# A change to a kernel

A Trainium2 kernel in Tile. Each change is traced through the code before it is run; then its result is given, and at the end why.

## The inputs

From the reference program:

~~~python
kernel_name = 'mk_cond_resid_d2_seqx_r4_6b83bc'
~~~

The reference program's inputs, by name, type and shape:

~~~text
x: float32 [16, 256, 256]
cond_8: float32 [16, 8]
L0_cond_W_up: float32 [8, 512, 256]
L0_cond_b_up: float32 [8, 512]
L0_cond_W_gate: float32 [8, 512, 256]
L0_cond_b_gate: float32 [8, 512]
L0_cond_W_down: float32 [8, 256, 512]
L0_cond_b_down: float32 [8, 256]
L1_cond_skill_gate: float32 [8, 256, 1024]
L1_cond_skill_up: float32 [8, 256, 1024]
L1_cond_skill_down: float32 [8, 1024, 256]
L1_cond_shared_gate: float32 [256, 1024]
L1_cond_shared_up: float32 [256, 1024]
L1_cond_shared_down: float32 [1024, 256]
~~~

## The kernel

This version passes the check below.

~~~python
from contextlib import ExitStack
import concourse.bass as bass
import concourse.tile as tile
from concourse import mybir
from concourse._compat import with_exitstack
F32 = mybir.dt.float32
I32 = mybir.dt.int32
AF = mybir.ActivationFunctionType
ALU = mybir.AluOpType
AX = mybir.AxisListType
FLT_MAX = 3.4028234663852886e38
B, S, D, E = 16, 256, 256, 8
H0, H1 = 512, 1024
P = 128
KD = D // P
K0 = H0 // P
KP = H1 // P // 2
NPR = B // 2
NA = 2 * B
NP2 = (NA - E) // 2
N2 = 2 * S
W0 = KD * H0
OG = W0 + 2 * K0 + KD
F0 = OG + W0
SCALE = 1.0 / 12
SPINS = 6
STEPS = (
    ("X", "A11", "B11"),
    ("Y", "A12", "B21"),
    ("X", "S2", "T2"),
    ("Q", "S1", "nT1"),
    ("X", "nS3", "nT3"),
    ("Y", "A22", "nT4"),
    ("Q", "nS4", "B22"),
)
OPENS = (True, True, False, True, False, True, False)
A_AT = {"A11": 0, "A12": 1, "A21": 2, "A22": 3}
S_AT = {"S1": 0, "S2": 1, "nS3": 2, "nS4": 3}
C11, C21, C12, C22 = range(4)
B_AT = {"B11": 0, "B21": 1, "T2": 2, "B22": 3, "nT1": 4, "nT3": 5, "nT4": 6}
UP, SINGLE_UP = 2, 8
@with_exitstack
def kernel_body(
    ctx: ExitStack,
    tc: tile.TileContext,
    x: bass.AP,
    cond: bass.AP,
    w0: bass.AP,
    w0d: bass.AP,
    wq: bass.AP,
    wd: bass.AP,
    out: bass.AP,
):
    nc = tc.nc
    SP, POOL = mybir.EngineType.SP, mybir.EngineType.Pool
    ctx.enter_context(tc.manual_schedule())
    const = ctx.enter_context(tc.tile_pool(name="const", bufs=1))
    wp = ctx.enter_context(tc.tile_pool(name="wp", bufs=2))
    work = ctx.enter_context(tc.tile_pool(name="work", bufs=2))
    dram = ctx.enter_context(tc.tile_pool(name="dram", bufs=1, space=bass.MemoryType.DRAM))
    ps = ctx.enter_context(tc.tile_pool(name="ps", bufs=2, space=bass.MemoryType.PSUM))
    x1d = dram.tile([B, P, KD, S], F32, name="x1d")
    def bank(tag, name):
        return ps.tile([P, N2], F32, tag=tag, name=name, bufs=1 if tag in "AB" else 2)
    def square(name):
        return work.tile([P, NA, NA], F32, tag="bt", name=name, bufs=7)
    lg = const.tile([P, B, E], F32, name="lg")
    nc.sync.dma_start(lg.rearrange("p b e -> p (b e)"), cond.partition_broadcast(P))
    def x_load(pr):
        t = work.tile([P, KD, N2], F32, tag="x0", name=f"x_{pr}", bufs=3)
        nc.sync.dma_start(t, x[pr])
        return t
    xs = {0: x_load(0)}
    idle = work.tile([P, N2], F32, tag="cp", name="idle", bufs=6)
    nc.vector.memset(idle, 1.0)
    spin = bank("Y", "spin")
    for _ in range(SPINS):
        nc.tensor.matmul(spin, lhsT=idle[:, :P], rhs=idle, start=True, stop=True)
    em8 = const.tile([P, E], F32, name="em8")
    for e in range(E):
        nc.vector.memset(em8[:, e : e + 1], float(e - E))
    em8b = em8.unsqueeze(1).to_broadcast([P, B, E])
    num = const.tile([P, NA], F32, name="num")
    for i in range(NA):
        nc.gpsimd.memset(num[:, i : i + 1], float(i))
    def over_experts(t):
        return t.unsqueeze(2).to_broadcast([P, B, E])
    ats = const.tile([P, NA], F32, name="ats")
    idx1 = const.tile([P, B], I32, name="idx1")
    def as_index(dst, src, shift, most):
        nc.vector.tensor_scalar(dst, src, float(shift), float(most), ALU.add, ALU.min)
    def first_largest(t, k):
        m = const.tile([P, B], F32, name=f"m_{k}")
        nc.vector.tensor_reduce(m, t, AX.X, ALU.max)
        cand = const.tile([P, B, E], F32, name=f"cand_{k}")
        nc.vector.tensor_tensor(cand, t, over_experts(m), ALU.is_equal)
        nc.vector.tensor_tensor(cand, cand, em8b, ALU.mult)
        at = ats[:, bass.ts(k, B)]
        nc.vector.tensor_reduce(at, cand, AX.X, ALU.min)
        return m, at
    m1, at1 = first_largest(lg, 0)
    as_index(idx1, at1, E, E - 1)
    exs_i = const.tile([P, NA], I32, name="exs_i")
    bs_i = const.tile([P, NA], I32, name="bs_i")
    wsort = const.tile([P, NA], F32, name="wsort")
    nwsort = const.tile([P, NA], F32, name="nwsort")
    def choices():
        hot = [const.tile([P, B, E], F32, name=f"hot_{k}") for k in range(2)]
        nc.vector.tensor_tensor(hot[0], em8b, over_experts(at1), ALU.is_equal)
        lg2 = const.tile([P, B, E], F32, name="lg2")
        nc.vector.tensor_scalar(lg2, hot[0], -2.0, 1.0, ALU.mult, ALU.add)
        nc.vector.scalar_tensor_tensor(lg2, lg2, FLT_MAX, lg, ALU.mult, ALU.min)
        _, at2 = first_largest(lg2, 1)
        nc.vector.tensor_tensor(hot[1], em8b, over_experts(at2), ALU.is_equal)
        nc.vector.tensor_scalar(ats, ats, float(-E), -1.0, ALU.max, ALU.min)
        rw = const.tile([P, B, E], F32, name="rw")
        nc.vector.tensor_tensor(rw, lg, over_experts(m1), ALU.subtract)
        nc.scalar.activation(rw, rw, AF.Exp)
        tot = const.tile([P, B], F32, name="tot")
        nc.vector.tensor_reduce(tot, rw, AX.X, ALU.add)
        nc.vector.reciprocal(tot, tot)
        nc.vector.tensor_tensor(rw, rw, over_experts(tot), ALU.mult)
        wts = const.tile([P, 2, B], F32, name="wts")
        for k in range(2):
            nc.vector.tensor_tensor(hot[k], rw, hot[k], ALU.mult)
            nc.vector.tensor_reduce(wts[:, k, :], hot[k], AX.X, ALU.add)
        den = const.tile([P, B], F32, name="den")
        nc.vector.tensor_tensor(den, wts[:, 0, :], wts[:, 1, :], ALU.add)
        nc.vector.reciprocal(den, den)
        wsc = const.tile([P, 2, B], F32, name="wsc")
        for k in range(2):
            nc.vector.tensor_tensor(wts[:, k, :], wts[:, k, :], den, ALU.mult)
        nc.vector.tensor_scalar(wsc, wts, SCALE, None, ALU.mult)
        nc.vector.scalar_tensor_tensor(wts, wts, 1.0 - SCALE, wsc, ALU.mult, ALU.add)
        return wts.rearrange("p k b -> p (k b)")
    def rows_of(t):
        return t.unsqueeze(2).to_broadcast([P, NA, NA])
    def cols_of(t):
        return t.unsqueeze(1).to_broadcast([P, NA, NA])
    def small(name):
        return const.tile([P, NA], F32, name=name)
    def order_of_work(wts):
        tt, red = nc.vector.tensor_tensor, nc.vector.tensor_reduce
        ab = square("ab")
        rank, count, base, left, pos, t = map(small, ("rank", "count", "base", "left", "pos", "t"))
        paired = small("paired")
        tt(ab, rows_of(ats), cols_of(ats), ALU.is_equal)
        yield
        red(count, ab, AX.X, ALU.add)
        yield
        low = square("low")
        tt(low, rows_of(num), cols_of(num), ALU.is_gt)
        yield
        tt(ab, ab, low, ALU.mult)
        yield
        red(rank, ab, AX.X, ALU.add)
        yield
        ci = const.tile([P, NA], I32, name="ci")
        nc.vector.tensor_copy(ci, count)
        nc.vector.tensor_single_scalar(ci, ci, -2, ALU.bitwise_and)
        nc.vector.tensor_copy(count, ci)
        tt(paired, rank, count, ALU.is_lt)
        yield
        tt(ab, rows_of(ats), cols_of(ats), ALU.is_gt)
        yield
        tt(ab, ab, cols_of(paired), ALU.mult)
        yield
        red(base, ab, AX.X, ALU.add)
        yield
        tt(base, base, rank, ALU.add)
        nc.vector.tensor_scalar(left, paired, -1.0, 1.0, ALU.mult, ALU.add)
        tt(low, low, cols_of(left), ALU.mult)
        yield
        red(t, low, AX.X, ALU.add)
        yield
        n_paired = const.tile([P, 1], F32, name="n_paired")
        red(n_paired, paired, AX.X, ALU.add)
        yield
        nc.vector.tensor_scalar(t, t, n_paired, None, ALU.add)
        tt(base, base, t, ALU.subtract)
        tt(base, base, paired, ALU.mult)
        yield
        tt(pos, base, t, ALU.add)
        at = square("at")
        tt(at, rows_of(num), cols_of(pos), ALU.is_equal)
        yield
        def sorted_(dst, v):
            got = square("got")
            tt(got, at, v, ALU.mult)
            red(dst, got, AX.X, ALU.add)
        sorted_(t, cols_of(ats))
        yield
        as_index(exs_i, t, E, E - 1)
        nb = num[:, :B].unsqueeze(1).unsqueeze(1).to_broadcast([P, NA, 2, B])
        got = square("got")
        tt(got.rearrange("p s (k b) -> p s k b", k=2), at.rearrange("p s (k b) -> p s k b", k=2), nb, ALU.mult)
        yield
        red(t, got, AX.X, ALU.add)
        yield
        as_index(bs_i, t, 0, B - 1)
        sorted_(wsort, cols_of(wts))
        yield
        nc.vector.tensor_scalar(nwsort, wsort, -1.0, None, ALU.mult)
    def held(t, i, most, engine=SP):
        return nc.values_load(
            t[0:1, i : i + 1],
            engines=[engine],
            min_val=0,
            max_val=most,
            skip_runtime_bounds_check_because="held between 0 and the largest index when it is made",
        )
    def l0_load(b):
        e = held(idx1, b, E - 1)
        w = work.tile([P, F0], F32, tag="c", name=f"w0_{b}")
        src = w0[bass.ds(e, 1)].rearrange("e p f -> (e p) f")
        for lo, hi in ((0, OG), (OG, F0)):
            nc.sync.dma_start(w[:, lo:hi], src[:, lo:hi])
        wdn = wp.tile([P, W0], F32, tag="d", name=f"w0d_{b}")
        nc.sync.dma_start(wdn, w0d[bass.ds(e, 1)].rearrange("e p f -> (e p) f"))
        return w, wdn
    def l0_up(b, w):
        pr, cols = b // 2, bass.ts(b % 2, S)
        wup = w[:, 0:W0].rearrange("p (c h) -> p c h", c=KD)
        wgt = w[:, OG:F0].rearrange("p (c h) -> p c h", c=KD)
        bu = w[:, W0 : W0 + K0]
        bg = w[:, W0 + K0 : W0 + 2 * K0]
        hid = work.tile([P, K0, S], F32, tag="bt", name=f"hid_{b}", bufs=7)
        for hh in range(K0 // 2):
            pu = bank("X", f"pu_{b}_{hh}").rearrange("p (j s) -> p j s", j=2)
            pg = bank("Q", f"pg_{b}_{hh}").rearrange("p (j s) -> p j s", j=2)
            for dst, wt in ((pu, wup), (pg, wgt)):
                for j in range(2):
                    for c in range(KD):
                        nc.tensor.matmul(
                            dst[:, j, :],
                            lhsT=wt[:, c, bass.ts(2 * hh + j, P)],
                            rhs=xs[pr][:, c, cols],
                            start=(c == 0),
                            stop=(c == KD - 1),
                        )
            for _ in range(2):
                next(order, None)
            sil = work.tile([P, 2, S], F32, tag="cp", name=f"sil_{b}_{hh}", bufs=6)
            for j in range(2):
                h = 2 * hh + j
                nc.scalar.activation(
                    sil[:, j, :], pu[:, j, :], AF.Silu, bias=bu[:, h : h + 1]
                )
                nc.vector.scalar_tensor_tensor(
                    hid[:, h, :], pg[:, j, :], bg[:, h : h + 1], sil[:, j, :],
                    ALU.add, ALU.mult,
                )
        return hid
    def l0_down(b, w, wdn, hid):
        pr, cols = b // 2, bass.ts(b % 2, S)
        wdn = wdn.rearrange("p (c d) -> p c d", c=K0)
        bd = w[:, W0 + 2 * K0 : OG]
        for c in range(KD):
            po = bank("AB"[c], f"po0_{b}_{c}")
            for h in range(K0):
                nc.tensor.matmul(
                    po[:, :S],
                    lhsT=wdn[:, h, bass.ts(c, P)],
                    rhs=hid[:, h, :],
                    start=(h == 0),
                    stop=(h == K0 - 1),
                )
            xv = xs[pr][:, c, cols]
            nc.vector.scalar_tensor_tensor(
                xv, po[:, :S], bd[:, c : c + 1], xv, ALU.add, ALU.add
            )
        nc.gpsimd.dma_start(x1d[b], xs[pr][:, :, cols])
        nc.gpsimd.dma_start(out[b], xs[pr][:, :, cols])
    class Unit:
        def __init__(self, n, experts=None, batches=None, at=None):
            self.n, self.at = n, at
            self.fixed_expert, self.fixed_batches = experts, batches
            self.width = 1 if at is not None and at >= 2 * NP2 else 2
            self.q, self.s = {}, {}
        def expert(self):
            if self.fixed_expert is not None:
                return self.fixed_expert
            if not hasattr(self, "e"):
                self.e = held(exs_i, self.at, E - 1)
            return self.e
        def batch(self, t, engine=SP):
            if self.fixed_batches is not None:
                return self.fixed_batches[t]
            return held(bs_i, self.at + t, B - 1, engine)
        def weight(self, t, sign=1):
            if self.at is None:
                return None
            v = wsort if sign > 0 else nwsort
            return v[:, self.at + t : self.at + t + 1]
        def load_q(self, j):
            t = wp.tile([P, 2, 4, P], F32, tag="q", name=f"q_{self.n}_{j}", bufs=6)
            src = wq[bass.ds(self.expert(), 1), j].rearrange("e p f -> (e p) f")
            nc.sync.dma_start(t.rearrange("p m k h -> p (m k h)"), src)
            self.q[j] = t
        def load_d(self):
            t = wp.tile([P, 4, KP, P], F32, tag="d", name=f"d_{self.n}")
            src = wd[bass.ds(self.expert(), 1)].rearrange("e p f -> (e p) f")
            nc.sync.dma_start(t.rearrange("p k j h -> p (k j h)"), src)
            self.d = t
        def load_x(self):
            t = work.tile([P, 7, S], F32, tag="xt", name=f"xt_{self.n}")
            for i in range(self.width):
                src = x1d[bass.ds(self.batch(i), 1)].rearrange("b p c s -> (b p) c s")
                nc.sync.dma_start(t[:, 2 * i : 2 * i + 2, :], src)
            self.xt = t
        def sums_x(self):
            if self.width == 2:
                self.sums_b(self.xt)
                self.x = {n: self.xt[:, i, :] for n, i in B_AT.items()}
        @staticmethod
        def sums_b(t):
            tt = nc.vector.tensor_tensor
            tt(t[:, 4:6, :], t[:, 0:3:2, :], t[:, 2:4, :], ALU.subtract)
            tt(t[:, 2, :], t[:, C22, :], t[:, 4, :], ALU.add)
            tt(t[:, 6, :], t[:, C21, :], t[:, 2, :], ALU.subtract)
        @staticmethod
        def sums_a(a, s):
            tt = nc.gpsimd.tensor_tensor
            tt(s("S1"), a("A21"), a("A22"), ALU.add)
            tt(s("S2"), s("S1"), a("A11"), ALU.subtract)
            tt(s("nS3"), a("A21"), a("A11"), ALU.subtract)
            tt(s("nS4"), s("S2"), a("A12"), ALU.subtract)
        def sums_q(self, j):
            if self.width == 2:
                s = wp.tile([P, 2, 4, P], F32, tag="s", name=f"s_{self.n}_{j}", bufs=5)
                q = self.q[j]
                self.sums_a(lambda n: q[:, :, A_AT[n], :], lambda n: s[:, :, S_AT[n], :])
                self.s[j] = s
        def sums_d(self):
            if self.width == 2:
                s = wp.tile([P, 4, KP, P], F32, tag="ds", name=f"ds_{self.n}")
                d = self.d
                self.sums_a(lambda n: d[:, A_AT[n]], lambda n: s[:, S_AT[n]])
                self.ds = s
        def add_out(self, ys):
            first = None
            for t in range(self.width):
                dst = out[bass.ds(self.batch(t, POOL), 1)].rearrange("b p c s -> (b p) c s")
                ins = nc.gpsimd.dma_start(dst, ys[:, :, t, :], accum_op=ALU.add)
                first = first or ins
    class Pair(Unit):
        def start(self):
            self.banks, self.copies, self.c, self.acts = {}, {}, {}, []
        def copy(self, j, n):
            t = work.tile([P, N2], F32, tag="cp", name=f"{n}_{self.n}_{j}", bufs=6)
            nc.scalar.activation(t, self.banks["X", j], AF.Copy)
            self.copies[n, j] = t
        def combine(self, j, block, n, tag, op):
            nc.vector.tensor_tensor(
                self.c[j][:, block].rearrange("p m s -> p (m s)"),
                self.copies[n, j], self.banks[tag, j], op,
            )
        def up(self, j, k):
            tag, a, b = STEPS[k]
            if k == 0:
                self.c[j] = work.tile([P, 4, 2, S], F32, tag="c", name=f"c_{self.n}_{j}")
            if OPENS[k]:
                self.banks[tag, j] = bank(tag, f"{tag}_{self.n}_{j}_{k}")
            for m in range(2):
                nc.tensor.matmul(
                    self.banks[tag, j][:, bass.ts(m, S)],
                    lhsT=self.q[j][:, m, A_AT[a], :] if a in A_AT else self.s[j][:, m, S_AT[a], :],
                    rhs=self.x[b],
                    start=OPENS[k] and m == 0,
                    stop=True,
                    skip_group_check=True,
                )
            if k == 0:
                self.copy(j, "u1")
            elif k == 1:
                self.combine(j, C11, "u1", "Y", ALU.add)
            elif k == 2:
                self.copy(j, "u2")
            elif k == 4:
                self.copy(j, "u3")
                self.combine(j, C22, "u3", "Q", ALU.subtract)
            elif k == 5:
                self.combine(j, C21, "u3", "Y", ALU.add)
            elif k == 6:
                self.combine(j, C12, "u2", "Q", ALU.subtract)
        def act(self, j):
            c = self.c[j]
            nc.scalar.activation(c[:, :, 0, :], c[:, :, 0, :], AF.Gelu_apprx_tanh)
            t = work.tile([P, 7, S], F32, tag="bt", name=f"bt_{self.n}_{j}", bufs=7)
            nc.vector.tensor_tensor(t[:, 0:4, :], c[:, :, 0, :], c[:, :, 1, :], ALU.mult)
            self.acts.append(t)
        def act_sums(self, j):
            self.sums_b(self.acts[j])
        def down(self, k):
            tag, a, b = STEPS[k]
            if k == 0:
                self.ys = work.tile([P, KD, 2, S], F32, tag="ys", name=f"ys_{self.n}")
            if OPENS[k]:
                self.banks[tag] = bank({"X": "A", "Q": "B", "Y": "Y"}[tag], f"d{tag}_{self.n}_{k}")
            src = self.d[:, A_AT[a]] if a in A_AT else self.ds[:, S_AT[a]]
            d = self.banks[tag][:, :S]
            for j in range(KP):
                nc.tensor.matmul(
                    d,
                    lhsT=src[:, j, :],
                    rhs=self.acts[j][:, B_AT[b], :],
                    start=OPENS[k] and j == 0,
                    stop=j == KP - 1,
                    skip_group_check=True,
                )
            def early(block):
                t = work.tile([P, S], F32, tag="dz", name=f"dz_{self.n}_{block}", bufs=4)
                w = self.weight(block // 2)
                nc.scalar.activation(t, self.banks["X"][:, :S], AF.Copy, scale=1.0 if w is None else w)
                self.copies[block] = t
            def late(block, tag, sign):
                t, src = self.copies[block], self.banks[tag][:, :S]
                dst = self.ys[:, block % 2, block // 2, :]
                w = self.weight(block // 2, sign)
                if w is None:
                    nc.vector.tensor_tensor(dst, t, src, ALU.add if sign > 0 else ALU.subtract)
                else:
                    nc.vector.scalar_tensor_tensor(dst, src, w, t, ALU.mult, ALU.add)
            if k == 0:
                early(C11)
            elif k == 1:
                late(C11, "Y", 1)
            elif k == 2:
                early(C12)
            elif k == 4:
                early(C22)
                early(C21)
                late(C22, "Q", -1)
            elif k == 5:
                late(C21, "Y", 1)
            elif k == 6:
                late(C12, "Q", -1)
                self.add_out(self.ys)
        def run(self, line):
            self.start()
            for j in range(KP):
                line.quarter()
                line.main(UP, lambda j=j: self.up(j, 0))
                line.main(UP, lambda j=j: self.up(j, 1))
                for k in (2, 3, 4, 5):
                    line.main(UP, lambda j=j, k=k: self.up(j, k))
                line.later(2 * UP, lambda j=j: self.up(j, 6))
                line.later(3 * UP, lambda j=j: self.act(j))
                line.later(6 * UP, lambda j=j: self.act_sums(j))
            for k in range(7):
                line.later(18 + 6 * k, lambda k=k: self.down(k))
            line.later(18 + 6 * 7, lambda: None)
    class Single(Unit):
        def up(self, j):
            pg, pu = bank("X", f"pg_{self.n}_{j}"), bank("Q", f"pu_{self.n}_{j}")
            for m, dst in enumerate((pg, pu)):
                for half in range(2):
                    for c in range(KD):
                        nc.tensor.matmul(
                            dst[:, bass.ts(half, S)],
                            lhsT=self.q[j][:, m, 2 * half + c, :],
                            rhs=self.xt[:, c, :],
                            start=(c == 0),
                            stop=(c == KD - 1),
                        )
            gel = work.tile([P, N2], F32, tag="cp", name=f"gel_{self.n}_{j}", bufs=6)
            act = work.tile([P, N2], F32, tag="cp", name=f"act_{self.n}_{j}", bufs=6)
            nc.scalar.activation(gel, pg, AF.Gelu_apprx_tanh)
            nc.vector.tensor_tensor(act, gel, pu, ALU.mult)
            self.acts.append(act)
        def down(self, j):
            if j == 0:
                self.po = bank("Y", f"po_{self.n}")
            for half in range(2):
                for c in range(KD):
                    nc.tensor.matmul(
                        self.po[:, bass.ts(c, S)],
                        lhsT=self.d[:, 2 * c + half, j, :],
                        rhs=self.acts[j][:, bass.ts(half, S)],
                        start=(j == 0 and half == 0 and c == 0),
                        stop=(j == KP - 1 and half == 1),
                        skip_group_check=True,
                    )
            if j == KP - 1:
                ys = work.tile([P, KD, 1, S], F32, tag="ys", name=f"ys_{self.n}")
                nc.scalar.activation(
                    ys.rearrange("p c t s -> p (c t s)"), self.po, AF.Copy, scale=self.weight(0)
                )
                self.add_out(ys)
        def run(self, line):
            self.acts = []
            for j in range(KP):
                line.quarter()
                line.main(SINGLE_UP, lambda j=j: self.up(j))
                line.later(SINGLE_UP, lambda j=j: self.down(j))
            line.later(SINGLE_UP, lambda: None)
    units = [Pair(0, E, (0, 1))]
    units += [Pair(1 + i, at=2 * i) for i in range(NP2)]
    units += [Single(1 + NP2 + i, at=2 * NP2 + i) for i in range(NA - 2 * NP2)]
    units += [Pair(len(units) + i, E, (2 * i, 2 * i + 1)) for i in range(1, NPR)]
    quarters = [(u, j) for u in units for j in range(KP)]
    Q_AHEAD, S_AHEAD = 5, 3
    class Line:
        def __init__(self):
            self.clock, self.waiting, self.at = 0, [], -1
        def main(self, time, f):
            f()
            self.clock += time
            self.flush(self.clock)
        def later(self, after, f):
            self.waiting.append((self.clock + after, len(self.waiting), f))
        def flush(self, until):
            while True:
                due = [w for w in self.waiting if w[0] <= until]
                if not due:
                    return
                first = min(due, key=lambda w: w[0])
                self.waiting.remove(first)
                first[2]()
        def quarter(self):
            self.at += 1
            n, j = divmod(self.at, KP)
            if self.at + Q_AHEAD < len(quarters):
                u, i = quarters[self.at + Q_AHEAD]
                u.load_q(i)
            if self.at + S_AHEAD < len(quarters):
                u, i = quarters[self.at + S_AHEAD]
                u.sums_q(i)
            if n + 1 < len(units):
                if j == 1:
                    units[n + 1].load_x()
                if j == 3:
                    units[n + 1].sums_x()
            if j == 0 and n:
                units[n].load_d()
            if j == 2:
                units[n].sums_d()
    pending, order = None, iter(())
    for b in range(B):
        w, wdn = l0_load(b)
        if b % 2 == 0 and b // 2 + 1 < NPR:
            xs[b // 2 + 1] = x_load(b // 2 + 1)
        hid = l0_up(b, w)
        if pending is not None:
            l0_down(*pending)
        pending = (b, w, wdn, hid)
        if b == 0:
            order = order_of_work(choices())
        if 8 <= b < 8 + Q_AHEAD:
            units[0].load_q(b - 8) if b < 12 else units[1].load_q(b - 12)
        if 10 <= b < 10 + S_AHEAD:
            units[0].sums_q(b - 10)
        if b == 13:
            units[0].load_x()
            units[0].sums_x()
    l0_down(*pending)
    units[0].load_d()
    line = Line()
    for u in units:
        u.run(line)
    line.flush(1 << 30)
def kernel(**inputs):
    import numpy as np
    import concourse.bacc as bacc
    from concourse.bass_utils import run_bass_kernel_spmd
    a = {k: np.asarray(v) for k, v in inputs.items()}
    def rows(w):
        *lead, r, f = w.shape
        w = w.reshape(*lead, r // P, P, f)
        w = np.swapaxes(w, -3, -2)
        return np.ascontiguousarray(w).reshape(*lead, P, (r // P) * f)
    def bias(v):
        return rows(v[..., None])
    def with_shared(w, s):
        return np.concatenate([a[w], a[s][None]], axis=0)
    w0 = np.concatenate(
        [
            rows(np.swapaxes(a["L0_cond_W_up"], 1, 2)),
            bias(a["L0_cond_b_up"]),
            bias(a["L0_cond_b_gate"]),
            bias(a["L0_cond_b_down"]),
            rows(np.swapaxes(a["L0_cond_W_gate"], 1, 2)),
        ],
        axis=-1,
    )
    wq = np.stack(
        [
            with_shared("L1_cond_skill_gate", "L1_cond_shared_gate"),
            with_shared("L1_cond_skill_up", "L1_cond_shared_up"),
        ]
    ).reshape(2, E + 1, KD, P, 2, KP, P)
    wq = wq.transpose(1, 5, 3, 0, 4, 2, 6).reshape(E + 1, KP, P, 2 * 4 * P)
    wd = with_shared("L1_cond_skill_down", "L1_cond_shared_down").reshape(E + 1, 2, KP, P, KD, P)
    wd = wd.transpose(0, 3, 4, 1, 2, 5).reshape(E + 1, P, 4 * KP * P)
    x = a["x"].reshape(NPR, N2, KD, P).transpose(0, 3, 2, 1)
    arrays = {
        "x_dram": x,
        "cond_dram": a["cond_8"].reshape(1, B * E),
        "w0_dram": w0,
        "w0d_dram": rows(np.swapaxes(a["L0_cond_W_down"], 1, 2)),
        "wq_dram": wq,
        "wd_dram": wd,
    }
    arrays = {k: np.ascontiguousarray(v) for k, v in arrays.items()}
    nc = bacc.Bacc("TRN2", target_bir_lowering=False, num_devices=1)
    args = [
        nc.dram_tensor(k, v.shape, mybir.dt.from_np(v.dtype), kind="ExternalInput").ap()
        for k, v in arrays.items()
    ]
    args.append(nc.dram_tensor("out_dram", (B, P, KD, S), F32, kind="ExternalOutput").ap())
    with tile.TileContext(nc) as tc:
        kernel_body(tc, *args)
    r = run_bass_kernel_spmd(nc, [arrays], core_ids=[0])
    y = r.results[0]["out_dram"]
    return np.ascontiguousarray(y.transpose(0, 3, 2, 1)).reshape(B, S, D)
~~~

## The check

Each version is built for the chip and then run in the instruction-level simulator with its race detector on. The run must end, and the outputs must be finite and agree with the reference within bounds. A version can fail by a data race, a semaphore race, a deadlock, NaN or inf, wrong values, a read of memory that it has not written, or a refusal by the build. The simulator fills memory that was never written with NaN and refuses most reads of bytes that still belong to an earlier tile. Tile gives a tile its slot at its first write; tiles of one tag take their slots in the order in which the code first writes them, while other ready work may be reordered; a deadlock over slots is found when the kernel is built.

## Change 1, to the kernel above

~~~diff
--- before.py
+++ after.py
@@ -211,19 +211,21 @@
         )
     def l0_load(b):
         e = held(idx1, b, E - 1)
-        w = work.tile([P, F0], F32, tag="c", name=f"w0_{b}")
         src = w0[bass.ds(e, 1)].rearrange("e p f -> (e p) f")
-        for lo, hi in ((0, OG), (OG, F0)):
-            nc.sync.dma_start(w[:, lo:hi], src[:, lo:hi])
-        wdn = wp.tile([P, W0], F32, tag="d", name=f"w0d_{b}")
+        w = wp.tile([P, OG], F32, tag="q", name=f"w0u_{b}", bufs=6), wp.tile(
+            [P, W0], F32, tag="s", name=f"w0g_{b}", bufs=5
+        )
+        nc.sync.dma_start(w[0], src[:, :OG])
+        nc.sync.dma_start(w[1], src[:, OG:])
+        wdn = wp.tile([P, W0], F32, tag="ds" if b % 2 else "d", name=f"w0d_{b}")
         nc.sync.dma_start(wdn, w0d[bass.ds(e, 1)].rearrange("e p f -> (e p) f"))
         return w, wdn
     def l0_up(b, w):
         pr, cols = b // 2, bass.ts(b % 2, S)
-        wup = w[:, 0:W0].rearrange("p (c h) -> p c h", c=KD)
-        wgt = w[:, OG:F0].rearrange("p (c h) -> p c h", c=KD)
-        bu = w[:, W0 : W0 + K0]
-        bg = w[:, W0 + K0 : W0 + 2 * K0]
+        wup = w[0][:, :W0].rearrange("p (c h) -> p c h", c=KD)
+        wgt = w[1].rearrange("p (c h) -> p c h", c=KD)
+        bu = w[0][:, W0 : W0 + K0]
+        bg = w[0][:, W0 + K0 : W0 + 2 * K0]
         hid = work.tile([P, K0, S], F32, tag="bt", name=f"hid_{b}", bufs=7)
         for hh in range(K0 // 2):
             pu = bank("X", f"pu_{b}_{hh}").rearrange("p (j s) -> p j s", j=2)
@@ -254,7 +256,7 @@
     def l0_down(b, w, wdn, hid):
         pr, cols = b // 2, bass.ts(b % 2, S)
         wdn = wdn.rearrange("p (c d) -> p c d", c=K0)
-        bd = w[:, W0 + 2 * K0 : OG]
+        bd = w[0][:, W0 + 2 * K0 :]
         for c in range(KD):
             po = bank("AB"[c], f"po0_{b}_{c}")
             for h in range(K0):
~~~

### Trace

1. The hunks.
- `l0_load`: the tile `w` (pool `work`, tag "c", [P, F0]) becomes `w0u_b` (pool `wp`, tag "q", [P, OG], bufs=6) and `w0g_b` (pool `wp`, tag "s", [P, W0], bufs=5), one SP DMA each. `wdn` goes to tag "ds" for odd b and stays on "d" for even b; both take the pool's bufs=2.
- `l0_up`: `wup`, `bu`, `bg` read `w[0]`, and `wgt` reads `w[1]`.
- `l0_down`: `bd` reads `w[0][:, W0 + 2 * K0 :]`.
- No PSUM bank, semaphore or engine choice is touched.

2. Shapes and indices. KD = 2, K0 = 4, W0 = 1024, OG = 1024 + 8 + 2 = 1034, F0 = 2058.
- `src[:, :OG]` has 1034 columns and fills `w[0]`, [128, 1034]. `src[:, OG:]` has 1024 columns and fills `w[1]`, [128, 1024].
- The host concatenates up (1024), b_up (4), b_gate (4), b_down (2), gate (1024). So `bu` = 1024:1028, `bg` = 1028:1032 and `bd` = 1032:1034, two columns for c = 0, 1.
- `w[1].rearrange("p (c h) -> p c h", c=KD)` gives [128, 2, 512], the shape of `wup`.
- Every byte read is written under the same name by the DMA in `l0_load`. Matmul operands, the activation bias and the vector pointer scalars remain fp32 in SBUF. The DMAs are plain fp32 copies with contiguous rows on 128 partitions.

3. Space. Which tags grow? Tag "q" held [P, 2, 4, 128] = 4096 B; it now holds 1034 × 4 = 4136 B, at most 4160 B with 32-byte padding, so six slots grow by up to 384 B. Tags "s", "d" and "ds" stay at 4096, 8192 and 8192 B. Tag "c" keeps the Pair tile [P, 4, 2, 256] = 8192 B and loses the 8232 B tile, shrinking by up to 128 B. The total, per partition:
- `work`: x0 3 × 4096 = 12288; cp 6 × 2048 = 12288; bt 7 × 7168 = 50176; c 16384; xt 2 × 7168 = 14336; ys 8192; dz 4096. Sum 117760.
- `wp`: q 24960; s 20480; d 16384; ds 16384. Sum 78208.
- `const`: eight [16, 8] tiles (lg, two cand, two hot, lg2, rw make seven; the count is corrected to seven) = 3584 B; sixteen 128 B tiles = 2048 B; about 450 B of smaller ones. About 6100 B.
- Total about 202,070 B. The Trainium skill, "SBUF — State Buffer", gives about 208 KiB usable, 212,992 B. Some 10 KiB remain. The total would tighten if q's slots were padded to a far coarser unit, 8 KiB each, which still adds more than fits; that padding rule is not in the printed code, and the existing 1024 B and 7168 B tiles give no sign of it.

4. Tag "q", six slots, now shared. The layer-0 loop prefetches into the same tag: `if 8 <= b < 8 + Q_AHEAD: units[0].load_q(b - 8) if b < 12 else units[1].load_q(b - 12)`. Order of first writes, with live tiles at each. `w0u_b` is last read through `bd` in `l0_down(b)`, which is written in trip b+1 after `l0_up(b+1)`.
- b = 0..8: at `l0_load(b)`, `w0u_{b-1}` and `w0u_b` are live: 2.
- end of b = 8: `w0u_8`, `q_0_0`: 2.
- b = 9 load: w8, q00, w9: 3. End: w9, q00, q01.
- b = 10 load: 4. End: w10, q00, q01, q02.
- b = 11 load: w10, w11, q00..q02: 5. End: w11, q00..q03.
- b = 12 load: w11, w12, q00..q03: 6. `l0_down(11)` frees w11, and `q_1_0` takes that slot: w12, q00..q03, q10: 6.
- b = 13 load: `w0u_13` is a seventh tile.

5. Can any of the six holders be released before `w0u_13` is written?
- `q_0_0`..`q_0_3` are read by `sums_q` and also by `Pair.up`: `lhsT=self.q[j][:, m, A_AT[a], :]` at steps k = 0 ("A11"), 1 ("A12") and 5 ("A22"). Those matmuls are in `u.run(line)`, after the loop. `q_1_0` is read later still.
- `w0u_12` is last read by `scalar_tensor_tensor(xv, po[:, :S], bd[:, c : c + 1], ...)` in `l0_down(12)`. In program order this follows `l0_up(13)`, whose matmuls read `wup` from `w0u_13`.
- By data alone `l0_down(12)` needs only `hid_12`, `wdn_12`, `bd`, `xs[6]` and banks A, B. The escape therefore depends on order. The kernel enters `tc.manual_schedule()`, whose code is not printed; its name, and the hand-made `Line` clock and `next(order, None)` interleaving, indicate that the written order is kept per engine. The Trainium skill, "PSUM — Partial Sum Buffer", states that the VectorE queue is strict FIFO and that matmuls start and complete in program order.
- In that order the cycle is: the `w0u_13` DMA waits for a slot; the slot waits for the `bd` read of `l0_down(12)` on VectorE; that read waits for `po0_12_c`, whose matmuls stand behind the `l0_up(13)` matmuls on TensorE; those wait for the `w0u_13` DMA.

6. Suppose instead that ready work is reordered. `l0_down(12)` then runs ahead, frees `w0u_12`, and `w0u_13` takes the slot. At b = 14 the same is needed of `l0_down(13)`, and at b = 15 of `l0_down(14)`. Each depends on `hid_b` (tag "bt", seven slots, at most four `square` tiles plus two `hid`), `wdn_b`, `bd`, `xs` and banks A/B, all available. With free reordering the cycle of step 5 opens and layer 0 runs on a single rotating slot. The finding of step 5 thus rests on the written order being kept.

7. Tag "s", five slots. `w0g_b` is last read by the gate matmuls of `l0_up(b)`. `sums_q(b - 10)` adds `s_0_0`, `s_0_1`, `s_0_2` at the ends of b = 10, 11, 12, held until unit 0 runs. At b = 13, 14, 15 the live set is three plus `w0g_b`: 4 of 5. In the main line `sums_q(3)` comes after all `w0g` are read. This tag has room.

8. Tags "d" and "ds". `w0d_b` is read in `l0_down(b)` in trip b+1; the next tile of its tag is `w0d_{b+2}`, so at most two are ever wanted, and one is already finished in program order. `units[0].load_d()` follows the last `l0_down`, and the first `sums_d` comes at j == 2 of unit 0. Nothing blocks.

9. Removed: the `w0_b` tiles on tag "c", with their waits on slot reuse. The tag now serves only `c_{n}_{j}`, and the first two find both slots unused. All new accesses go through pool tiles with tracked writes and reads, so no unordered access appears.

10. Weighing. Indices, dtypes, space and tags "s", "d", "ds", "c" close. Tag "q" needs seven live tiles at `l0_load(13)` against bufs=6, five of them pinned until after the loop and the sixth released only by work written after the consumers of the seventh. Under the manual schedule this is a cycle over slots that the build should report before any run. A pass is possible only if `l0_down(12)` is moved ahead of `l0_up(13)`. The forecast is a deadlock.

Verdict before the run: it deadlocks (chance of passing: 14 in 100).

### Result

The version deadlocked.

~~~text
DeadlockException: Deadlock detected!
Tile w0u_13_953 (needed by I-955, InstDMACopy from kernel.py::218) is waiting for a slot of tag 'q' of pool 'wp' (bufs=6); all of that tag's slots are held by q_0_0_702, q_0_1_758, q_0_2_816, q_0_3_877, q_1_0_940, w0u_12_887.
If the tiles on a line above must be live at the same time, raise bufs= for their tag or give some of them another tag.
  line 613, in kernel: with tile.TileContext(nc) as tc:
~~~

## Trying a fix

Steps 4 and 5 found this fault: `w0u_13` is the seventh tile on tag "q" with bufs=6, and the message's six holders are those listed there. A repair can supply a seventh slot; raising bufs on both "q" allocations keeps the new tile placement.

~~~diff
--- before.py
+++ after.py
@@ -213,5 +213,5 @@
         e = held(idx1, b, E - 1)
         src = w0[bass.ds(e, 1)].rearrange("e p f -> (e p) f")
-        w = wp.tile([P, OG], F32, tag="q", name=f"w0u_{b}", bufs=6), wp.tile(
+        w = wp.tile([P, OG], F32, tag="q", name=f"w0u_{b}", bufs=7), wp.tile(
             [P, W0], F32, tag="s", name=f"w0g_{b}", bufs=5
         )
@@ -296,5 +296,5 @@
             return v[:, self.at + t : self.at + t + 1]
         def load_q(self, j):
-            t = wp.tile([P, 2, 4, P], F32, tag="q", name=f"q_{self.n}_{j}", bufs=6)
+            t = wp.tile([P, 2, 4, P], F32, tag="q", name=f"q_{self.n}_{j}", bufs=7)
             src = wq[bass.ds(self.expert(), 1), j].rearrange("e p f -> (e p) f")
             nc.sync.dma_start(t.rearrange("p m k h -> p (m k h)"), src)
~~~

Trips 13, 14 and 15 each need five prefetched `q` tiles and two `w0u` tiles: seven. `l0_down(b - 1)` frees one before the next load, and the main line needs six. The extra slot costs 4160 B, raising the total to about 206,200 B of about 208 KiB. Tags "s", "d" and "ds" show no further cycle. The remaining risk is space or a fault the deadlock hid; a pass is likely. Chance of passing: 90 in 100.

The patched version passed the check.

The run confirms that seven slots on tag "q" suffice and that the build stays within space; the patched version was not run on a chip. The patch cures the fault for the check, keeps the whole change and adds no order. It gives up 4160 B per partition. Both "q" allocations now state bufs=7, and no run tested either edit alone. A seventh slot was not the only repair open: by the count of step 4, writing `l0_down(b - 1)` ahead of `l0_load(b)`, or loading `q_1_0` after the loop, would also keep the peak at six.

## Why change 1 failed

The deciding rule comes from the message: tiles of one tag that must be live at the same time may not outnumber its bufs. A tile that only later-written work frees counts as live, and under this kernel's schedule that work was not moved ahead.

Before the change the layer-0 up and gate weights and biases were on tag "c", so "q" held only the five prefetched tiles during the loop.

On a chip. The build stops while the instructions are being ordered, so no program exists and nothing reaches a chip.

The trace in hindsight. Steps 4 and 5 decided it, and their count of seven live tiles at `l0_load(13)` holds.

Step 3 has two slips in the `const` count. "eight [16, 8] tiles" is false: there are seven, as the step itself corrects. The smaller tiles (em8, idx1, m_0, m_1, tot, den, n_paired) come to 356 B, or 384 B with 32-byte padding, not "about 450 B". Neither slip changes the finding on space.

Step 4's "b = 0..8" entry counts two live tiles at each load, but at b = 0 there is no earlier `w0u`, so one is live. The peak is unaffected.

Step 5 inferred the kept order from the name of `tc.manual_schedule()`, whose code is not printed, and from the hand-made interleaving. The deadlock settles step 6's doubt: `l0_down(12)` was not moved ahead of `l0_up(13)`. Step 3's guess about 8 KiB padding is settled by the patched version, which builds with the same tile sizes and one slot more.

To carry over. When a change moves a tile onto a pool tag that other tiles also use, count the tiles of that tag live at each first write, including those held until after a loop and those freed only by later-written work that the schedule does not move ahead, and compare the peak with bufs.
